# A change to a kernel

A Trainium2 kernel in raw Bass. Each change is traced through the code before it is run; then its result is given, and at the end why.

## The inputs

The reference program's inputs, by name, type and shape:

~~~text
x: float32 [128, 128, 2048]
itok_B_0_15: int32 [128]
itok_B_8_3872: int32 [128]
L0_cond_weights: float32 [16, 128, 128]
L1_cond_log_dt: float32 [128]
L1_cond_C: float32 [128, 64, 2]
L1_cond_log_A_real: float32 [128, 64]
L1_cond_A_imag: float32 [128, 64]
L1_cond_D: float32 [128]
~~~

## The kernel

This version passes the check below. Parts that the changes do not touch are left out, as marked.

~~~python
import concourse.bass as bass
from concourse import mybir
from contextlib import ExitStack
B, H, T = 128, 128, 2048
P = 128
N = 64
NCOND = 16
CHUNK = 256
NSEG = 2
SEG = T // NSEG
NCH = SEG // CHUNK
NBLK = SEG // P
BANK = 512
NQ = SEG // BANK
SLOTS = 4
GROUPS = H // SLOTS
AHEAD = 4
ROWS_FIRST = B + AHEAD
SETUP = 2, 4, 19, 20, 28, 29
ROW_GROUPS = (B - AHEAD) // SLOTS
PAD = 1024
PIECE = 256
COPIES = 16
KROW = P + CHUNK
ROUND = 12582912.0
LOG2E = 1.4426950408889634
LN2 = (0.693359375, -2.12194440e-4)
TWO_PI = (6.28125, 1.9350051879882812e-3, 3.019915981956752e-7)
INV_2PI = 0.15915494309189535
SIN_SCALE = 6.283185
EXP_POLY = [1 / 5040, 1 / 720, 1 / 120, 1 / 24, 1 / 6, 0.5, 1.0, 1.0]
HIGH, LOW = 17, 16
NEXP = HIGH + LOW
NTRIG = 2 * NEXP
COL_P1, COL_P2, COL_Q1, COL_Q2 = 0, HIGH, 2 * HIGH, 2 * HIGH + LOW
COL_M, COL_R, COL_DP = NTRIG, NTRIG + 2, NTRIG + 4
NCOL = NTRIG + 5
HS = 16
C_EYE, C_SWAP, C_ONES, C_TAU, C_OFF, C_EXP, C_DELTA = 0, 128, 256, 384, 384 + NTRIG, 384 + 2 * NTRIG, 384 + 2 * NTRIG + NEXP
NCONST = C_DELTA + CHUNK
def s4d_program(nc, x, cond, length, weights, log_dt, c_in, log_a_real, a_imag, d_in, const_in, out):
    fp32, fp32r, int32, uint8 = mybir.dt.float32, mybir.dt.float32r, mybir.dt.int32, mybir.dt.uint8
    ALU = mybir.AluOpType
    ACT = mybir.ActivationFunctionType
    x1_dram = [nc.dram_tensor(f"x1_scratch{i}", (B, H * SEG + PAD), fp32, kind="Internal").ap() for i in range(NSEG)]
    k_dram = nc.dram_tensor("k_scratch", (H, COPIES, 3 * KROW), fp32, kind="Internal").ap()
    b_dram = nc.dram_tensor("b_scratch", (H, P, 4 * P), fp32, kind="Internal").ap()
    edge_dram = nc.dram_tensor("edge_scratch", (H, P, B), fp32, kind="Internal").ap()
    ctx = ExitStack()
    with ctx:
        def sb(name, shape, dt=fp32):
            return ctx.enter_context(nc.sbuf_tensor(name, shape, dt))
        def sem(name):
            return ctx.enter_context(nc.semaphore(name))
        decay = sb("decay", [P, H, NEXP])
        decay_cols = decay[:, :, :].rearrange("p h k -> p (h k)")
        tile = [decay_cols[:, i * SEG:(i + 1) * SEG] for i in range(SLOTS)]
        row_x = [sb(f"row_x{i}", [P, SEG]) for i in range(SLOTS)]
        row_y = [sb(f"row_y{i}", [P, SEG]) for i in range(SLOTS)]
        u_hi = [sb(f"u_hi{i}", [P, NBLK, B], fp32r) for i in range(2)]
        u_lo = [sb(f"u_lo{i}", [P, NBLK, B], fp32r) for i in range(2)]
        u_odd = [sb(f"u_odd{i}", [P, NBLK // 2, B]) for i in range(2)]
        w_all = sb("w_all", [P, NCOND, P])
        w_sel = [sb(f"w_sel{i}", [P, P]) for i in range(SLOTS)]
        const = sb("const", [P, NCONST])
        eye, swap = const[:, C_EYE:C_EYE + P], const[:, C_SWAP:C_SWAP + P]
        tau, off = const[:, C_TAU:C_TAU + NTRIG], const[:, C_OFF:C_OFF + NTRIG]
        tau_exp, delta = const[:, C_EXP:C_EXP + NEXP], const[:, C_DELTA:C_DELTA + CHUNK]
        cond_sb = sb("cond_sb", [1, NSEG * B], int32)
        len_i = sb("len_i", [P, 1], int32)
        len_f = sb("len_f", [P, 1])
        step_i = decay_cols[:, 0:T].bitcast(int32)
        mask = sb("mask", [P, T], uint8)
        table = sb("table", [P, H, NCOL])
        par = [sb(f"par{i}", [P, NCOL]) for i in range(SLOTS)]
        outer = sb("outer", [P, 2, CHUNK])
        e_mat = [sb(f"e_mat{i}", [P, CHUNK]) for i in range(SLOTS)]
        e_hi = [sb(f"e_hi{i}", [P, CHUNK], fp32r) for i in range(SLOTS)]
        e_lo = [sb(f"e_lo{i}", [P, CHUNK], fp32r) for i in range(SLOTS)]
        halves = sb("halves", [P, N])
        m_mat = [sb(f"m_mat{i}", [P, P]) for i in range(2)]
# ... lines 82 to 85 left out
        b_hi, b_lo = [b[:, 0, :, :] for b in b_mat], [b[:, 1, :, :] for b in b_mat]
        k_rows = [sb(f"k_rows{i}", [COPIES, 3, KROW]) for i in range(2)]
        toep = [sb(f"toep{i}", [P, P]) for i in range(SLOTS)]
        t_hi = [sb(f"t_hi{i}", [P, CHUNK], fp32r) for i in range(SLOTS)]
        t_lo = [sb(f"t_lo{i}", [P, CHUNK], fp32r) for i in range(SLOTS)]
        state = [sb(f"state{i}", [P, P]) for i in range(NCH)]
        edge = [sb(f"edge{i}", [P, P]) for i in range(2)]
        s_hi = [sb(f"s_hi{i}", [P, P], fp32r) for i in range(NCH)]
        s_lo = [sb(f"s_lo{i}", [P, P], fp32r) for i in range(NCH)]
        set_up = ctx.enter_context(ExitStack())
        def early(name, shape):
            return set_up.enter_context(nc.sbuf_tensor(name, shape, fp32))
# ... lines 98 to 111 left out
        set_up.close()
        x_hi = [sb(f"x_hi{i}", [P, SEG], fp32r) for i in range(2)]
        x_lo = [sb(f"x_lo{i}", [P, SEG], fp32r) for i in range(2)]
        w_hi = [sb(f"w_hi{i}", [P, P], fp32r) for i in range(2)]
        w_lo = [sb(f"w_lo{i}", [P, P], fp32r) for i in range(2)]
        bank = [ctx.enter_context(nc.psum_tensor(f"bank{i}", [P, BANK], fp32)) for i in range(8)]
        y_bank, t_bank, s_bank, gen_bank, row_bank = bank[0:2], bank[2:4], bank[4:6], bank[6], bank[7]
        b_part = gen_bank[:, 0:CHUNK].rearrange("p (a n) -> p a n", a=2)
        k_part = gen_bank[:, CHUNK:2 * CHUNK]
        consts_in = sem("consts_in")
        pads_zeroed = sem("pads_zeroed")
        x_loaded = [sem(f"x_loaded{i}") for i in range(SLOTS)]
        w_in = sem("w_in")
        w_ready = sem("w_ready")
        w_picked = sem("w_picked")
        x1_stored = [sem(f"x1_stored{i}") for i in range(SLOTS)]
        row_halved = sem("row_halved")
        row_split = sem("row_split")
        row_made = sem("row_made")
        row_taken = sem("row_taken")
        dve_step = sem("dve_step")
        pool_step = sem("pool_step")
        steps_made = sem("steps_made")
        base_arg = sem("base_arg")
        base_trig = sem("base_trig")
        base_done = sem("base_done")
        turned_done = sem("turned_done")
# ... lines 139 to 147 left out
        gen_made = sem("gen_made")
        b_half = sem("b_half")
# ... lines 150 to 153 left out
        e_split = sem("e_split")
        k_made = sem("k_made")
        k_half = sem("k_half")
        k_ready = sem("k_ready")
        ck_split = sem("ck_split")
# ... lines 159 to 188 left out
        def row_groups(eng, group, *setup):
            group(0)
            for first, last, share in zip((1,) + SETUP, SETUP + (GROUPS,), setup + (None,)):
                with eng.Fori(first, last) as g:
                    group(g)
                if share:
                    share()
            for g in range(GROUPS, ROWS_FIRST // SLOTS):
                group(g)
        def channel_groups(eng, group):
            group(0, 0, True)
            with eng.Fori(1, ROW_GROUPS - 1) as g:
                group(g, 0, True)
            group(ROW_GROUPS - 1, 0, True)
            for g in range(ROW_GROUPS, GROUPS):
                group(g, 0, False)
            with eng.Fori(GROUPS, NSEG * GROUPS - 1) as g:
                group(g, 1, False)
            group(NSEG * GROUPS - 1, 1, False)
        def later(g, j, seg, d):
            k, gd = g * SLOTS + (j + d), g + (j + d) // SLOTS
            if isinstance(g, int):
                if k >= NSEG * H:
                    return None
                seg = k // H
            return seg, k, gd
        def states_before(seg, k):
            return k * NCH if seg == 0 else k * (NCH - 1) + H
        def splits_before(seg, k):
            return k * (NCH - 1) if seg == 0 else k * NCH - H
        def mats_before(seg, k):
            return k * 2 if seg == 0 else k + H
        def e_before(seg, k):
            return k * 3
        block = ctx.enter_context(nc.Block())
        NSETUP = 7
        @block.sync
        def _(sp):
            sp.dma_start(const[:, :], const_in).then_inc(w_in, 16)
            sp.dma_start(w_all[:, :, :], weights.rearrange("k c d -> c k d")).then_inc(w_in, 16)
            for dst, src in ((cond_sb[:, 0:B], cond.rearrange("(a b) -> a b", a=1)),
                             (cond_sb[:, B:2 * B], cond.rearrange("(a b) -> a b", a=1)),
# ... lines 231 to 235 left out
            def load_row(n, j, seg, b):
                if not (isinstance(n, int) and n < SLOTS):
                    sp.wait_ge(row_made, n * NQ - (SLOTS - 1) * NQ)
                sp.dma_start(row_x[j][:, :], x[bass.ds(b, 1), :, seg * SEG:(seg + 1) * SEG].rearrange("a c t -> (a c) t")).then_inc(x_loaded[j], 16)
            def rows(g, seg):
                for j in range(SLOTS):
                    n = g * SLOTS + j
                    load_row(n, j, seg, n if seg == 0 else n - B)
            def load_x1(seg, k, j, gd):
                if isinstance(k, int) and k % H == 0:
                    for i in range(SLOTS):
                        sp.wait_ge(x1_stored[i], 16 * (B // SLOTS) * (seg + 1))
                if not (isinstance(k, int) and k < SLOTS):
                    sp.wait_ge(x2_stored[j], gd * 16)
                sp.dma_start(tile[j], x1_dram[seg][:, bass.ds(k * SEG - seg * H * SEG, SEG)]).then_inc(x1_loaded[j], 16)
            def store_kernel(k, j):
                i = j % 2
                sp.wait_ge(k_ready, k + 1)
                sp.dma_start(k_dram[bass.ds(k, 1), :, :].rearrange("a s w -> (a s) w"), k_rows[i][:, :, :].rearrange("s n w -> s (n w)")).then_inc(k_stored[i], 16)
            def load_toeplitz(seg, k, j, gd):
                if seg == 0:
                    sp.wait_ge(k_stored[j % 2], gd * 32 + (j // 2 + 1) * 16)
                else:
                    sp.wait_ge(y_made, k * NQ - 3 * NQ)
                row = k_dram[bass.ds(k - seg * H, 1), 0:1, 0:1]
                for n, dst, first in ((1, t_hi[j][:, :].bitcast(fp32), 0), (2, t_lo[j][:, :].bitcast(fp32), 0), (0, toep[j][:, :], P)):
                    skewed = bass.AP(row.tensor, row.offset + (n * KROW + first), [[3 * KROW + P // COPIES, COPIES], [1, P // COPIES], [1, CHUNK - first]])
                    sp.dma_start(dst, skewed).then_inc(toep_loaded[j], 16)
            def store_x2(seg, k, j):
                sp.wait_ge(y_taken, k * NQ + NQ)
                sp.dma_start(out[:, bass.ds(k - seg * H, 1), seg * SEG:(seg + 1) * SEG].rearrange("b a t -> b (a t)"), tile[j]).then_inc(x2_stored[j], 16)
            def load_edge(k, j):
                i = j % 2
                if isinstance(k, int) and k < H + 2:
                    sp.wait_ge(edge_saved[i], 16 * (H // 2))
                else:
                    sp.wait_ge(y_made, k * NQ - NQ)
                sp.dma_start(edge[i][:, :], edge_dram[bass.ds(k - H, 1), :, :].rearrange("a n b -> (a n) b")).then_inc(edge_loaded[i], 16)
            def store_b(k, j):
                sp.wait_ge(b_ready, k + 1)
                sp.dma_start(b_dram[bass.ds(k, 1), :, :].rearrange("a s n -> (a s) n"), b_mat[j][:, :, :, :].bitcast(fp32).rearrange("s h a n -> s (h a n)")).then_inc(b_stored[j], 16)
            def load_b(k, j):
                if isinstance(k, int) and k < H + SLOTS:
                    sp.wait_ge(b_stored[j], 16 * GROUPS)
                sp.wait_ge(y_made, k * NQ - 3 * NQ)
                sp.dma_start(b_mat[j][:, :, :, :].bitcast(fp32).rearrange("s h a n -> s (h a n)"), b_dram[bass.ds(k - H, 1), :, :].rearrange("a s n -> (a s) n")).then_inc(b_loaded[j], 16)
            rows(0, 0)
            with sp.Fori(1, SETUP[-1] + 1) as g:
                rows(g, 0)
            sp.wait_ge(pads_zeroed, 2)
            for k in range(2):
                store_kernel(k, k)
                store_b(k, k)
            with sp.Fori(SETUP[-1] + 1, GROUPS) as g:
                rows(g, 0)
# ... lines 291 to 294 left out
            for k in range(2):
                load_x1(0, k, k, 0)
            for n in range(ROWS_FIRST, ROWS_FIRST + 3):
                load_row(n, n % SLOTS, 1, n - B)
            def channels(g, seg, with_rows):
                for j in range(SLOTS):
                    k = g * SLOTS + j
                    after, then, third = (later(g, j, seg, d) for d in (1, 2, 3))
                    j1, j2, j3 = ((j + d) % SLOTS for d in (1, 2, 3))
                    if then:
                        load_x1(then[0], then[1], j2, then[2])
                    if after and after[0] == 0:
                        load_toeplitz(0, k + 1, j1, after[2])
                    if then and then[0] == 1:
                        load_toeplitz(1, k + 2, j2, then[2])
                    if third and third[0] == 1:
                        load_b(k + 3, j3)
                    if with_rows and not (isinstance(g, int) and k + 3 >= B - AHEAD):
                        load_row(k + ROWS_FIRST + 3, j3, 1, k + AHEAD + 3)
                    if then and then[0] == 0:
                        store_kernel(k + 2, j2)
                        store_b(k + 2, j2)
                    if seg == 0:
                        sp.wait_ge(s_ready, states_before(0, k) + NCH)
                        sp.dma_start(edge_dram[bass.ds(k, 1), :, :].rearrange("a n b -> (a n) b"), edge[j % 2][:, :]).then_inc(edge_saved[j % 2], 16)
                    if then and then[0] == 1:
                        load_edge(k + 2, j2)
                    store_x2(seg, k, j)
            channel_groups(sp, channels)
            for j in range(SLOTS):
                sp.wait_ge(x2_stored[j], 16 * NSEG * GROUPS)
        @block.gpsimd
        def _(pool):
            done = [0]
            def link(ins):
                done[0] += 1
                ins.then_inc(pool_step, 1)
                pool.wait_ge(pool_step, done[0])
            for i in range(2):
                pool.memset(k_rows[i][:, :, CHUNK:KROW], 0.0).then_inc(pads_zeroed, 1)
            pool.iota(step_i, [[1, T]], base=0, channel_multiplier=0).then_inc(steps_made, 1)
            pool.wait_ge(turned_kept, 2)
            pool.wait_ge(consts_in, 16 * (NSETUP + 1))
            pool.wait_ge(w_in, 32)
            def bc(ap, k):
                return ap.unsqueeze(2).to_broadcast([P, HS, k])
# ... lines 341 to 362 left out
            def make_e(seg, k, j):
# ... lines 364 to 366 left out
                if seg == 0:
                    pool.tensor_copy(ck[j % 2][:, :], ck_all[:, bass.ds(k, 1), :].rearrange("p a n -> p (a n)"))
                pool.tensor_copy(par[j][:, :], table[:, bass.ds(k - seg * H, 1), :].rearrange("p a k -> p (a k)")).then_inc(par_ready, 1)
                pool.wait_ge(par_ready, k + 1)
                for n, (p0, q0) in enumerate(((COL_P1, COL_Q1), (COL_P2, COL_Q2))):
# ... lines 372 to 375 left out
                pool.wait_ge(e_ready, e_before(seg, k) + 2)
                pool.tensor_tensor(e_mat[j][:, :], outer[:, 0, CHUNK - 1::-1], outer[:, 1, CHUNK - 1::-1], ALU.add).then_inc(e_ready, 1)
            for k in range(SLOTS):
                if k:
# ... lines 380 to 385 left out
            def split_row(m, j):
                i = j % 2
                pool.wait_ge(row_halved, m + 1)
                pool.tensor_tensor(w_lo[i][:, :], w_sel[j][:, :], w_hi[i][:, :].bitcast(fp32), ALU.subtract)
                for at in range(0, SEG, PIECE):
                    cols = slice(at, at + PIECE)
                    last = pool.tensor_tensor(x_lo[i][:, cols], row_x[j][:, cols], x_hi[i][:, cols].bitcast(fp32), ALU.subtract)
                last.then_inc(row_split, 1)
            for m in range(2):
                split_row(m, m)
            def channels(g, with_rows):
                for j in range(SLOTS):
                    make_e(0, g * SLOTS + j, j)
                    if with_rows or j < 2:
                        split_row(g * SLOTS + (j - 2), (j + 2) % SLOTS)
# ... lines 401 to 408 left out
        def _(act):
            def base_sines():
                act.wait_ge(base_arg, 1)
                nc.scalar.activation(trig_out[:, :, :], trig_arg[:, :, :], ACT.Sin, scale=SIN_SCALE).then_inc(base_trig, 1)
            def pick_w(n, j):
                if isinstance(n, int) and n == 0:
                    act.wait_ge(w_ready, 1)
                if not (isinstance(n, int) and n < SLOTS):
                    act.wait_ge(row_made, n * NQ - (SLOTS - 1) * NQ)
                which = act.value_load(cond_sb[0:1, bass.ds(n, 1)], min_val=0, max_val=NCOND - 1)
                nc.scalar.activation(w_sel[j][:, :], w_all[:, bass.ds(which, 1), :].rearrange("c k d -> c (k d)"), ACT.Copy).then_inc(w_picked, 1)
            def halve_x(m, j, q):
                i, n, cols = j % 2, m + ROWS_FIRST, slice(q * BANK, (q + 1) * BANK)
                if q == 0:
                    act.wait_ge(x_loaded[j], n * 4 + (16 - j * 4))
                ins = nc.scalar.activation(x_hi[i][:, cols], row_x[j][:, cols], ACT.Copy)
                if q == NQ - 1:
                    ins.then_inc(row_halved, 1)
            def halve_w(m, j):
                n = m + ROWS_FIRST
                act.wait_ge(row_made, n * NQ - NQ)
                which = act.value_load(cond_sb[0:1, bass.ds(n, 1)], min_val=0, max_val=NCOND - 1)
                w = w_all[:, bass.ds(which, 1), :].rearrange("c k d -> c (k d)")
                nc.scalar.activation(w_sel[j][:, :], w, ACT.Copy)
                nc.scalar.activation(w_hi[j % 2][:, :], w, ACT.Copy)
            def take_row(n, j, q, from_bank):
                if q == 0 and not (isinstance(n, int) and n < SLOTS):
                    act.wait_ge(x1_stored[j], n * 4 - j * 4)
                act.wait_ge(row_made, n * NQ + (q + 1))
                nc.scalar.activation(row_y[j][:, q * BANK:(q + 1) * BANK], from_bank[:, :], ACT.Copy).then_inc(row_taken, 1)
            def store_row(n, j, seg, b):
                act.wait_ge(row_taken, n * NQ + NQ)
                act.dma_start(x1_dram[seg][bass.ds(b, 1), 0:H * SEG].rearrange("a (h t) -> (a h) t", t=SEG), row_y[j][:, :]).then_inc(x1_stored[j], 16)
            def rows(g):
                for j in range(SLOTS):
                    n = g * SLOTS + j
                    for q in range(NQ):
                        take_row(n, j, q, bank[(j % 2) * NQ + q])
                        if q == 0:
                            pick_w(n + 2, (j + 2) % SLOTS)
                    if isinstance(g, int) and g >= GROUPS:
                        store_row(n, j, 1, n - B)
                    else:
                        store_row(n, j, 0, n)
            def keep_parameters():
                act.wait_ge(turned_done, 5)
                for n, dst in enumerate((ar_t[:, :], f_t[:, :], table[:, :, COL_M], table[:, :, COL_M + 1])):
                    last = nc.scalar.activation(dst, bank[4][:, n * P:(n + 1) * P], ACT.Copy)
                last.then_inc(turned_kept, 1)
                nc.scalar.activation(ck_all[:, :, 0], bank[5][:, 0:P], ACT.Copy).then_inc(turned_kept, 1)
            def make_sines(half):
                act.wait_ge(sin_arg, H // HS)
                part = table[:, half * (H // 2):(half + 1) * (H // 2), 0:NTRIG]
                nc.scalar.activation(part, part, ACT.Sin, scale=SIN_SCALE).then_inc(sin_done, 1)
            def halve_k(k, j):
                act.wait_ge(k_made, k + 1)
                row = k_rows[j % 2]
                nc.scalar.activation(row[:, 1, 0:CHUNK].bitcast(fp32r), row[:, 0, 0:CHUNK], ACT.Copy).then_inc(k_half, 1)
            def keep_b(k, j):
                act.wait_ge(gen_made, k + 1)
                if not (isinstance(k, int) and k < SLOTS):
                    act.wait_ge(b_stored[j], k * 4 - j * 4)
                nc.scalar.activation(b_hi[j], b_part, ACT.Copy).then_inc(b_half, 1)
            def halve_e(seg, k, j):
                act.wait_ge(e_ready, e_before(seg, k) + 3)
                nc.scalar.activation(e_hi[j][:, :], e_mat[j][:, :], ACT.Copy).then_inc(e_half, 1)
            def first_matrices(k):
                for e in ((0, 1), (2,))[k]:
                    halve_e(0, e, e)
                halve_k(k, k)
                keep_b(k, k)
            act.wait_ge(consts_in, 16 * (NSETUP + 1))
            pick_w(0, 0)
            pick_w(1, 1)
            row_groups(act, rows, base_sines, keep_parameters, lambda: make_sines(0), lambda: make_sines(1), lambda: first_matrices(0), lambda: first_matrices(1))
            def keep_u(k, j, q):
                act.wait_ge(u_made, k * NQ + (q + 1))
                blocks = t_bank[q][:, :].rearrange("s (k b) -> s k b", b=B)
                nc.scalar.activation(u_odd[j % 2][:, 2 * q:2 * q + 2, :], blocks[:, 1::2, :], ACT.Copy)
                nc.scalar.activation(u_hi[j % 2][:, 4 * q:4 * q + 4, :], blocks, ACT.Copy).then_inc(u_half, 1)
            def keep_s(seg, k, j, c):
                made = states_before(seg, k) + c
                act.wait_ge(s_made, made)
                if c == NCH and not (isinstance(k, int) and k < 2):
                    act.wait_ge(edge_saved[j % 2], k * 8 - j % 2 * 8)
                dst = edge[j % 2] if c == NCH else state[c]
                nc.scalar.activation(dst[:, :], s_bank[j % 2][:, (c - 1) * P:c * P], ACT.Copy).then_inc(s_ready, 1)
                if c < NCH:
                    act.wait_ge(s_ready, made)
                    nc.scalar.activation(s_hi[c][:, :], state[c][:, :], ACT.Copy).then_inc(s_half, 1)
            def halve_edge(k, j, gd):
                act.wait_ge(edge_loaded[j % 2], gd * 32 + (j // 2 + 1) * 16 - 16 * H // 2)
                act.wait_ge(y_made, k * NQ)
                nc.scalar.activation(s_hi[0][:, :], edge[j % 2][:, :], ACT.Copy).then_inc(s_half, 1)
            for q in range(NQ):
                keep_u(0, 0, q)
# ... lines 505 to 507 left out
            def channels(g, seg, with_rows):
                for j in range(SLOTS):
                    k = g * SLOTS + j
                    j1, j2 = (j + 1) % SLOTS, (j + 2) % SLOTS
                    after, then, third = (later(g, j, seg, d) for d in (1, 2, 3))
                    if seg == 1:
                        halve_edge(k, j, g)
                    next_row = with_rows and not (isinstance(g, int) and k + 1 >= B - AHEAD)
                    keep_s(seg, k, j, 1)
                    if next_row:
                        halve_w(k + 1, j1)
                        halve_x(k + 1, j1, 0)
                    if after:
                        keep_u(k + 1, j1, 0)
                    keep_s(seg, k, j, 2)
                    if then and then[0] == 0:
                        halve_k(k + 2, j2)
                    if after:
                        keep_u(k + 1, j1, 1)
                    keep_s(seg, k, j, 3)
                    if then and then[0] == 0:
                        keep_b(k + 2, j2)
                    if with_rows:
                        take_row(k + ROWS_FIRST, j, 0, row_bank)
                    if next_row:
                        halve_x(k + 1, j1, 1)
                    if third:
                        halve_e(third[0], k + 3, (j + 3) % SLOTS)
                    if seg == 0:
                        keep_s(seg, k, j, NCH)
                    if with_rows:
                        take_row(k + ROWS_FIRST, j, 1, row_bank)
                        store_row(k + ROWS_FIRST, j, 1, k + AHEAD)
            channel_groups(act, channels)
        @block.vector
        def _(dve):
            done = [0]
            def link(ins):
                done[0] += 1
                ins.then_inc(dve_step, 1)
                dve.wait_ge(dve_step, done[0])
            v = nc.vector
            dve.wait_ge(w_in, 32)
            v.tensor_tensor(w_all[:, :, :], w_all[:, :, :], eye.unsqueeze(1).to_broadcast([P, NCOND, P]), ALU.add).then_inc(w_ready, 1)
            dve.wait_ge(consts_in, 16 * (NSETUP + 1))
            link(v.tensor_copy(len_f[:, :], len_i[:, :]))
            (are, ar, ai, k, r, t, er, xr, xi, nr, den, rd, qr, qi, c2r, c2i, lr, li, w0, w1, w2) = (base[:, n, :] for n in range(21))
# ... lines 555 to 572 left out
            exp_steps(v, link, er, e4[0:4], ex_i[:, 0:N])
            dve.wait_ge(base_trig, 1)
            link(v.tensor_tensor(xr, er, trig_out[:, 1, :], ALU.mult))
            link(v.tensor_tensor(xi, er, trig_out[:, 0, :], ALU.mult))
# ... lines 577 to 581 left out
            def complex_mult(o_re, o_im, a_re, a_im, b_re, b_im, conj=False):
                link(v.tensor_tensor(w0, a_re, b_re, ALU.mult))
                link(v.tensor_tensor(w1, a_im, b_im, ALU.mult))
                link(v.tensor_tensor(o_re, w0, w1, ALU.add if conj else ALU.subtract))
                link(v.tensor_tensor(w0, a_im, b_re, ALU.mult))
                link(v.tensor_tensor(w1, a_re, b_im, ALU.mult))
                link(v.tensor_tensor(o_im, w0, w1, ALU.subtract if conj else ALU.add))
# ... lines 589 to 595 left out
            for n, (one, two) in enumerate(((ar, ar), (trig_arg[:, 0, :], trig_arg[:, 0, :]), (lr, li), (li, lr), (c2r, c2i))):
# ... lines 597 to 601 left out
                else:
                    v.tensor_copy(turned[:, n, N:P], two).then_inc(base_done, 1)
            dve.wait_ge(steps_made, 1)
            link(v.tensor_scalar(mask[:, :], step_i, len_f[:, 0:1], None, ALU.is_lt))
            v.tensor_tensor(halves[:, :], eye[:, 0:N], swap[:, 0:N], ALU.add).then_inc(halves_made, 1)
            dve.wait_ge(turned_kept, 2)
            v.tensor_tensor(ck_all[:, :, 1], bank[5][:, 0:P], ck_all[:, :, 0].bitcast(fp32), ALU.subtract).then_inc(ck_split, 1)
            for q in range(H // HS):
# ... lines 610 to 612 left out
                exp_steps(v, link, decay_cols[:, q * HS * NEXP:(q + 1) * HS * NEXP], [e[:, :] for e in ex[0:4]], ex_i[:, :])
            dve.sem_inc(decay_done, 1)
            def mats(seg, k, j):
                i, p = j % 2, par[j]
                dve.wait_ge(par_ready, k + 1)
                if seg == 0 and not (isinstance(k, int) and k < 2):
                    dve.wait_ge(gen_made, k - 1)
                if not (isinstance(k, int) and k < 4):
                    dve.wait_ge(y_made, k * NQ - 3 * NQ)
                def pairs(dst, col):
                    return v.tensor_tensor(dst[:, :].rearrange("p (a n) -> p a n", a=2), halves[:, :].unsqueeze(1).to_broadcast([P, 2, N]),
                                           p[:, col:col + 2].unsqueeze(2).to_broadcast([P, 2, N]), ALU.mult)
                pairs(r_mat[j], COL_R).then_inc(mats_ready, 1)
                if seg == 0:
                    pairs(m_mat[i], COL_M).then_inc(mats_ready, 1)
            def keep_k(k, j):
                i = j % 2
                dve.wait_ge(gen_made, k + 1)
                if not (isinstance(k, int) and k < 2):
                    dve.wait_ge(k_stored[i], k * 8 - i * 8)
                v.scalar_tensor_tensor(k_rows[i][:, 0, 0:CHUNK], delta[0:COPIES, CHUNK - 1::-1], par[j][0:COPIES, COL_DP:COL_DP + 1],
                                       k_part[0:COPIES, :], ALU.mult, ALU.add).then_inc(k_made, 1)
            def split_k(k, j):
                row = k_rows[j % 2]
                dve.wait_ge(k_half, k + 1)
                v.tensor_tensor(row[:, 2, 0:CHUNK].bitcast(fp32r), row[:, 0, 0:CHUNK], row[:, 1, 0:CHUNK], ALU.subtract).then_inc(k_ready, 1)
            def split_b(k, j):
                dve.wait_ge(b_half, k + 1)
                v.tensor_tensor(b_lo[j], b_part, b_hi[j].bitcast(fp32), ALU.subtract).then_inc(b_ready, 1)
            def split_e(k, j):
                dve.wait_ge(e_half, k + 1)
                v.tensor_tensor(e_lo[j][:, :], e_mat[j][:, :], e_hi[j][:, :].bitcast(fp32), ALU.subtract).then_inc(e_split, 1)
            def split_u(k, j, q):
                dve.wait_ge(u_half, k * NQ + (q + 1))
                blocks = slice(4 * q, 4 * q + 4)
                v.tensor_tensor(u_lo[j % 2][:, blocks, :], t_bank[q][:, :].rearrange("s (k b) -> s k b", b=B),
                                u_hi[j % 2][:, blocks, :].bitcast(fp32), ALU.subtract).then_inc(u_ready, 1)
            def split_s(seg, k, j, c):
                dve.wait_ge(s_half, splits_before(seg, k) + (c + seg))
                whole = edge[j % 2] if c == 0 else state[c]
                v.tensor_tensor(s_lo[c][:, :], whole[:, :], s_hi[c][:, :].bitcast(fp32), ALU.subtract).then_inc(s_split, 1)
            def take_y(seg, k, j, q):
                dve.wait_ge(y_made, k * NQ + (q + 1))
                dve.sem_inc(y_seen, 1)
                cols = slice(q * BANK, (q + 1) * BANK)
                v.copy_predicated(tile[j][:, cols], mask[:, seg * SEG + q * BANK:seg * SEG + (q + 1) * BANK], y_bank[q][:, :]).then_inc(y_taken, 1)
            dve.wait_ge(pads_zeroed, 2)
            for k in range(2):
                mats(0, k, k)
                split_e(k, k)
            for k in range(2):
                keep_k(k, k)
                split_k(k, k)
                split_b(k, k)
                if k == 0:
                    mats(0, 2, 2)
                    split_e(2, 2)
            for q in range(NQ):
                split_u(0, 0, q)
            def channels(g, seg, with_rows):
                for j in range(SLOTS):
                    k = g * SLOTS + j
                    j1, j2 = (j + 1) % SLOTS, (j + 2) % SLOTS
                    after, then = later(g, j, seg, 1), later(g, j, seg, 2)
                    if seg == 1:
                        split_s(seg, k, j, 0)
                    split_s(seg, k, j, 1)
                    third = later(g, j, seg, 3)
                    if third:
                        mats(third[0], k + 3, (j + 3) % SLOTS)
                    if after:
                        split_u(k + 1, j1, 0)
                    if then and then[0] == 0:
                        keep_k(k + 2, j2)
                    split_s(seg, k, j, 2)
                    if then and then[0] == 0:
                        split_k(k + 2, j2)
                    if after:
                        split_u(k + 1, j1, 1)
                    split_s(seg, k, j, 3)
                    take_y(seg, k, j, 0)
                    if then and then[0] == 0:
                        split_b(k + 2, j2)
                    if third:
                        split_e(k + 3, (j + 3) % SLOTS)
                    take_y(seg, k, j, 1)
            channel_groups(dve, channels)
        @block.tensor
        def _(pe):
            mm = nc.tensor.matmul
            pe.wait_ge(w_in, 32)
            def turn_parameters():
                pe.wait_ge(base_done, 1)
                for n in range(5):
                    nc.tensor.transpose(bank[4 + n // 4][:, (n % 4) * P:(n % 4 + 1) * P], turned[:, n, :], eye).then_inc(turned_done, 1)
            def row_product(n, j, q, to_bank):
                if q == 0:
                    pe.wait_ge(x_loaded[j], n * 4 + (16 - j * 4))
                    pe.wait_ge(w_picked, n + 1)
                if not (isinstance(n, int) and n < 2):
                    pe.wait_ge(row_taken, n * NQ + (q + 1 - 2 * NQ))
                mm(to_bank[:, :], w_sel[j][:, :], row_x[j][:, q * BANK:(q + 1) * BANK], start=True, stop=True).then_inc(row_made, 1)
            def rows(g):
                for j in range(SLOTS):
                    for q in range(NQ):
                        row_product(g * SLOTS + j, j, q, bank[(j % 2) * NQ + q])
            def turn(k, j, q):
                if not (isinstance(k, int) and k == 0):
                    pe.wait_ge(u_ready, k * NQ + (q - 1))
                for n in range(4):
                    at = (4 * q + n) * P
                    ins = nc.tensor.transpose(t_bank[q][:, n * P:(n + 1) * P], tile[j][:, at:at + P], eye)
                ins.then_inc(u_made, 1)
            def make_mats(k, j):
                i = j % 2
                pe.wait_ge(e_ready, e_before(0, k) + 3)
                pe.wait_ge(mats_ready, mats_before(0, k) + 2)
                pe.wait_ge(e_split, k + 1)
                if not (isinstance(k, int) and k == 0):
                    pe.wait_ge(b_ready, k)
                split_mm(k_part, ck[i][:, 0:1].to_broadcast([P, P]), ck[i][:, 1:2].to_broadcast([P, P]), e_hi[j][:, :], e_lo[j][:, :], start=True, stop=True)
                for p in range(2):
                    ins = mm(b_part[:, p, :], e_mat[j][:, p * P:(p + 1) * P], m_mat[i][:, :], start=True, stop=True)
                ins.then_inc(gen_made, 1)
            def split_mm(to, w_hi, w_lo, m_hi, m_lo, start, stop):
                mm(to, w_hi, m_hi, start=start, stop=False, skip_group_check=True)
                mm(to, w_hi, m_lo, start=False, stop=False, skip_group_check=True)
                return mm(to, w_lo, m_hi, start=False, stop=stop, skip_group_check=True)
            def row_in_parts(m, j, q):
                i, cols = j % 2, slice(q * BANK, (q + 1) * BANK)
                if q == 0:
                    pe.wait_ge(row_split, m + 1)
                pe.wait_ge(row_taken, m * NQ + (ROWS_FIRST * NQ + q))
                split_mm(row_bank[:, :], w_hi[i][:, :], w_lo[i][:, :], x_hi[i][:, cols], x_lo[i][:, cols], start=True, stop=True).then_inc(row_made, 1)
            def drive(seg, k, j):
                i, n = j % 2, NCH - seg
                if seg == 0:
                    pe.wait_ge(b_ready, k + 1)
                else:
                    pe.wait_ge(b_loaded[j], k * 4 + (16 - j * 4 - 4 * H))
                pe.wait_ge(u_ready, k * NQ + NQ)
                if not (isinstance(k, int) and k < 2):
                    pe.wait_ge(s_ready, states_before(seg, k - 1))
                u = [a[i][:, :, :].rearrange("s (c p) b -> s c p b", p=2)[:, 0:n, :, :] for a in (u_hi, u_lo)]
                for p in range(2):
                    ins = split_mm(s_bank[i][:, 0:n * P], b_hi[j][:, p, :], b_lo[j][:, p, :], u[0][:, :, p, :], u[1][:, :, p, :],
                                   start=(p == 0), stop=(p == 1))
                if seg == 0:
                    ins.then_inc(s_made, 1)
            def advance(seg, k, j, c):
                if c == 0:
                    pe.wait_ge(edge_loaded[j % 2], k * 8 + (16 - j % 2 * 8 - 8 * H))
                    whole = edge[j % 2]
                else:
                    pe.wait_ge(s_ready, states_before(seg, k) + c)
                    whole = state[c]
                mm(s_bank[j % 2][:, c * P:(c + 1) * P], r_mat[j][:, :], whole[:, :], start=False, stop=True, skip_group_check=True).then_inc(s_made, 1)
            def chunk_columns(c):
                return y_bank[c // 2][:, (c % 2) * CHUNK:(c % 2 + 1) * CHUNK]
            def from_chunk(k, j, c):
                i, y = j % 2, chunk_columns(c)
                split_mm(y, u_hi[i][:, 2 * c, :], u_lo[i][:, 2 * c, :], t_hi[j][:, CHUNK - 1::-1], t_lo[j][:, CHUNK - 1::-1], start=(c % 2 == 0), stop=False)
                mm(y[:, P:CHUNK], u_odd[i][:, c, :], toep[j][:, P - 1::-1], start=False, stop=True, skip_group_check=True)
            def from_state(seg, k, j, c):
                pe.wait_ge(s_split, splits_before(seg, k) + (c + seg))
                ins = split_mm(chunk_columns(c), s_hi[c][:, :], s_lo[c][:, :], e_hi[j][:, CHUNK - 1::-1], e_lo[j][:, CHUNK - 1::-1], start=False, stop=True)
                if c % 2:
                    ins.then_inc(y_made, 1)
            def channels(g, seg, with_rows):
                for j in range(SLOTS):
                    k = g * SLOTS + j
                    j1, j2 = (j + 1) % SLOTS, (j + 2) % SLOTS
                    after, then = later(g, j, seg, 1), later(g, j, seg, 2)
                    drive(seg, k, j)
                    if seg == 1:
                        pe.wait_ge(mats_ready, mats_before(1, k) + 1)
                    pe.wait_ge(toep_loaded[j], k * 12 + (48 - j * 12))
                    pe.wait_ge(e_split, k + 1)
                    for c in range(NCH):
                        if c >= 1 - seg and c < NCH - seg:
                            advance(seg, k, j, c)
                        if c % 2 == 0 and not (isinstance(k, int) and k == 0):
                            pe.wait_ge(y_taken, k * NQ + (c // 2 - 1))
                        from_chunk(k, j, c)
                        if c - 1 >= 1 - seg:
                            from_state(seg, k, j, c - 1)
                        if c == 0 and after:
                            pe.wait_ge(x1_loaded[j1], after[2] * 16 + 16)
                            for q in range(NQ):
                                turn(k + 1, j1, q)
                        if c == 0 and then and then[0] == 0:
                            make_mats(k + 2, j2)
                        if with_rows and c % 2:
                            row_in_parts(k, j, c // 2)
                    from_state(seg, k, j, NCH - 1)
            row_groups(pe, rows, None, turn_parameters, None, None, lambda: make_mats(0, 0), lambda: make_mats(1, 1))
            pe.wait_ge(turned_kept, 2)
            pe.wait_ge(row_taken, ROWS_FIRST * NQ)
            pe.wait_ge(x1_loaded[0], 16)
            for q in range(NQ):
                turn(0, 0, q)
            channel_groups(pe, channels)
_INS = ["x", "itok_B_0_15", "itok_B_8_3872", "L0_cond_weights", "L1_cond_log_dt", "L1_cond_C",
        "L1_cond_log_A_real", "L1_cond_A_imag", "L1_cond_D"]
def _constants(np):
    c = np.zeros((P, NCONST), np.float32)
    rows = np.arange(P)
    c[rows, C_EYE + rows] = 1.0
    c[rows, C_SWAP + (rows + N) % P] = 1.0
    c[:, C_ONES:C_ONES + P] = 1.0
    high, low = 16.0 * np.arange(HIGH), np.arange(LOW)
    c[:, C_TAU:C_TAU + NTRIG] = np.concatenate([high, high, low, low])
# ... lines 825 to 830 left out
def kernel(**inputs):
# ... lines 832 to 836 left out
    for name, a in [(n, np.ascontiguousarray(inputs[n])) for n in _INS] + [("constants", _constants(np))]:
        arrays[f"in_{name}"] = a
        args.append(nc.dram_tensor(f"in_{name}", a.shape, mybir.dt.from_np(a.dtype), kind="ExternalInput").ap())
    out = nc.dram_tensor("out_0", (B, H, T), mybir.dt.float32, kind="ExternalOutput").ap()
# ... lines 841 to 844 left out
~~~

## The check

Each version is built for the chip and then run in the instruction-level simulator with its race detector on. The run must end, and the outputs must be finite and agree with the reference within bounds. A version can fail by a data race, a semaphore race, a deadlock, NaN or inf, wrong values, a read of memory that it has not written, or a refusal by the build. The simulator fills memory that was never written with NaN and refuses most reads of bytes that still belong to an earlier tile.

## Change 1, to the kernel above

~~~diff
--- before.py
+++ after.py
@@ -52,6 +52,9 @@
             return ctx.enter_context(nc.sbuf_tensor(name, shape, dt))
         def sem(name):
             return ctx.enter_context(nc.semaphore(name))
+        views = ExitStack()
+        tile_r = [views.enter_context(nc.sbuf_tensor(f"tile_r{i}", [P, SEG], fp32r)) for i in range(SLOTS)]
+        views.close()
         decay = sb("decay", [P, H, NEXP])
         decay_cols = decay[:, :, :].rearrange("p h k -> p (h k)")
         tile = [decay_cols[:, i * SEG:(i + 1) * SEG] for i in range(SLOTS)]
@@ -66,6 +69,7 @@
         eye, swap = const[:, C_EYE:C_EYE + P], const[:, C_SWAP:C_SWAP + P]
         tau, off = const[:, C_TAU:C_TAU + NTRIG], const[:, C_OFF:C_OFF + NTRIG]
         tau_exp, delta = const[:, C_EXP:C_EXP + NEXP], const[:, C_DELTA:C_DELTA + CHUNK]
+        eye_r = sb("eye_r", [P, P], fp32r)
         cond_sb = sb("cond_sb", [1, NSEG * B], int32)
         len_i = sb("len_i", [P, 1], int32)
         len_f = sb("len_f", [P, 1])
@@ -123,6 +127,7 @@
         x_loaded = [sem(f"x_loaded{i}") for i in range(SLOTS)]
         w_in = sem("w_in")
         w_ready = sem("w_ready")
+        eye_made = sem("eye_made")
         w_picked = sem("w_picked")
         x1_stored = [sem(f"x1_stored{i}") for i in range(SLOTS)]
         row_halved = sem("row_halved")
@@ -304,6 +309,8 @@
                     if then:
                         load_x1(then[0], then[1], j2, then[2])
                     if after and after[0] == 0:
+                        if not (isinstance(k, int) and k == 0):
+                            store_b(k + 1, j1)
                         load_toeplitz(0, k + 1, j1, after[2])
                     if then and then[0] == 1:
                         load_toeplitz(1, k + 2, j2, then[2])
@@ -313,7 +320,6 @@
                         load_row(k + ROWS_FIRST + 3, j3, 1, k + AHEAD + 3)
                     if then and then[0] == 0:
                         store_kernel(k + 2, j2)
-                        store_b(k + 2, j2)
                     if seg == 0:
                         sp.wait_ge(s_ready, states_before(0, k) + NCH)
                         sp.dma_start(edge_dram[bass.ds(k, 1), :, :].rearrange("a n b -> (a n) b"), edge[j % 2][:, :]).then_inc(edge_saved[j % 2], 16)
@@ -426,8 +432,8 @@
                     ins.then_inc(row_halved, 1)
             def halve_w(m, j):
                 n = m + ROWS_FIRST
+                which = act.value_load(cond_sb[0:1, bass.ds(n, 1)], min_val=0, max_val=NCOND - 1)
                 act.wait_ge(row_made, n * NQ - NQ)
-                which = act.value_load(cond_sb[0:1, bass.ds(n, 1)], min_val=0, max_val=NCOND - 1)
                 w = w_all[:, bass.ds(which, 1), :].rearrange("c k d -> c (k d)")
                 nc.scalar.activation(w_sel[j][:, :], w, ACT.Copy)
                 nc.scalar.activation(w_hi[j % 2][:, :], w, ACT.Copy)
@@ -460,10 +466,6 @@
                 act.wait_ge(sin_arg, H // HS)
                 part = table[:, half * (H // 2):(half + 1) * (H // 2), 0:NTRIG]
                 nc.scalar.activation(part, part, ACT.Sin, scale=SIN_SCALE).then_inc(sin_done, 1)
-            def halve_k(k, j):
-                act.wait_ge(k_made, k + 1)
-                row = k_rows[j % 2]
-                nc.scalar.activation(row[:, 1, 0:CHUNK].bitcast(fp32r), row[:, 0, 0:CHUNK], ACT.Copy).then_inc(k_half, 1)
             def keep_b(k, j):
                 act.wait_ge(gen_made, k + 1)
                 if not (isinstance(k, int) and k < SLOTS):
@@ -475,9 +477,10 @@
             def first_matrices(k):
                 for e in ((0, 1), (2,))[k]:
                     halve_e(0, e, e)
-                halve_k(k, k)
                 keep_b(k, k)
             act.wait_ge(consts_in, 16 * (NSETUP + 1))
+            act.wait_ge(w_in, 32)
+            nc.scalar.activation(eye_r[:, :], eye, ACT.Copy).then_inc(eye_made, 1)
             pick_w(0, 0)
             pick_w(1, 1)
             row_groups(act, rows, base_sines, keep_parameters, lambda: make_sines(0), lambda: make_sines(1), lambda: first_matrices(0), lambda: first_matrices(1))
@@ -520,17 +523,15 @@
                     if after:
                         keep_u(k + 1, j1, 0)
                     keep_s(seg, k, j, 2)
-                    if then and then[0] == 0:
-                        halve_k(k + 2, j2)
                     if after:
                         keep_u(k + 1, j1, 1)
                     keep_s(seg, k, j, 3)
-                    if then and then[0] == 0:
-                        keep_b(k + 2, j2)
                     if with_rows:
                         take_row(k + ROWS_FIRST, j, 0, row_bank)
                     if next_row:
                         halve_x(k + 1, j1, 1)
+                    if then and then[0] == 0:
+                        keep_b(k + 2, j2)
                     if third:
                         halve_e(third[0], k + 3, (j + 3) % SLOTS)
                     if seg == 0:
@@ -632,6 +633,10 @@
                     dve.wait_ge(k_stored[i], k * 8 - i * 8)
                 v.scalar_tensor_tensor(k_rows[i][:, 0, 0:CHUNK], delta[0:COPIES, CHUNK - 1::-1], par[j][0:COPIES, COL_DP:COL_DP + 1],
                                        k_part[0:COPIES, :], ALU.mult, ALU.add).then_inc(k_made, 1)
+            def halve_k(k, j):
+                row = k_rows[j % 2]
+                dve.wait_ge(k_made, k + 1)
+                v.tensor_copy(row[:, 1, 0:CHUNK].bitcast(fp32r), row[:, 0, 0:CHUNK]).then_inc(k_half, 1)
             def split_k(k, j):
                 row = k_rows[j % 2]
                 dve.wait_ge(k_half, k + 1)
@@ -662,6 +667,7 @@
                 split_e(k, k)
             for k in range(2):
                 keep_k(k, k)
+                halve_k(k, k)
                 split_k(k, k)
                 split_b(k, k)
                 if k == 0:
@@ -686,9 +692,11 @@
                         keep_k(k + 2, j2)
                     split_s(seg, k, j, 2)
                     if then and then[0] == 0:
-                        split_k(k + 2, j2)
+                        halve_k(k + 2, j2)
                     if after:
                         split_u(k + 1, j1, 1)
+                    if then and then[0] == 0:
+                        split_k(k + 2, j2)
                     split_s(seg, k, j, 3)
                     take_y(seg, k, j, 0)
                     if then and then[0] == 0:
@@ -721,7 +729,7 @@
                     pe.wait_ge(u_ready, k * NQ + (q - 1))
                 for n in range(4):
                     at = (4 * q + n) * P
-                    ins = nc.tensor.transpose(t_bank[q][:, n * P:(n + 1) * P], tile[j][:, at:at + P], eye)
+                    ins = nc.tensor.transpose(t_bank[q][:, n * P:(n + 1) * P].bitcast(fp32r), tile_r[j][:, at:at + P], eye_r[:, :])
                 ins.then_inc(u_made, 1)
             def make_mats(k, j):
                 i = j % 2
@@ -809,6 +817,7 @@
             pe.wait_ge(turned_kept, 2)
             pe.wait_ge(row_taken, ROWS_FIRST * NQ)
             pe.wait_ge(x1_loaded[0], 16)
+            pe.wait_ge(eye_made, 1)
             for q in range(NQ):
                 turn(0, 0, q)
             channel_groups(pe, channels)
~~~

### Trace

1. The hunks, in order.
- `tile_r[0..3]`: fp32r `[P, SEG]` tensors, allocated and released by `views.close()` before `decay`.
- `eye_r`: new fp32r `[P, P]` tensor; new semaphore `eye_made`.
- SP `channels`: `store_b(k + 2, j2)` becomes `store_b(k + 1, j1)`, skipped for k = 0; touches `b_ready`, `b_stored`, `b_mat`, `b_dram`.
- ACT `halve_w`: `value_load` of `cond_sb` moves above the `row_made` wait.
- ACT loses `halve_k` and its two calls; touches `k_made`, `k_half`, `k_rows`.
- ACT gains `wait_ge(w_in, 32)` and a copy of `eye` into `eye_r`.
- ACT `keep_b(k + 2, j2)` moves behind `take_row` and `halve_x`; touches `gen_bank`, `b_half`.
- DVE gains `halve_k`; `split_k` moves behind `split_u(k + 1, j1, 1)`.
- PE `turn` reads `tile_r[j]` and `eye_r` and writes `t_bank[q]` as fp32r; PE waits on `eye_made`.

2. Who writes `eye_r` before its first read? ACT copies `eye` after `w_in` reaches 32, the total of the two DMAs `const` and `w_all`. PE runs `pe.wait_ge(eye_made, 1)` ahead of `turn(0, 0, 0)`. One increment exists, so the wait has one meaning. `eye_r` adds 512 bytes a partition; the space total cannot be formed, since lines 82 to 85 and 98 to 111 are left out.

3. Where does `tile_r` lie? Four tensors of 1024 × 4 bytes take 16384 bytes. `decay` takes 128 × 33 × 4 = 16896 bytes and is the first allocation after the release. The intent is that `tile_r[i]` covers the bytes of `tile[i] = decay_cols[:, i * SEG:(i + 1) * SEG]`. Whether the addresses match is the allocator's matter and is not printed.

4. Who writes under the name `tile_r`? The name occurs twice: at the allocation and as the input of the transpose in `turn`. `load_x1` still has `sp.dma_start(tile[j], x1_dram[seg]...)`, and `take_y` still has `v.copy_predicated(tile[j][:, cols], ...)`. Both go through `decay`, as do `pool.iota(step_i, ...)` and the DVE `exp_steps` on `decay_cols`. So `turn(0, 0, 0)` reads `tile_r[0][:, 0:128]`, a released tensor that no instruction writes. If the addresses match, the bytes were last written as `decay`, and the simulator refuses a read of bytes that belong to another tile. If they do not match, the bytes are unwritten or belong to some other tensor. Either way the read is of the kind that the check rejects. The timing is sound, since `pe.wait_ge(x1_loaded[0], 16)` precedes it; the fault is ownership, and it holds on every schedule.

5. Is there a precedent that keeps reuse legal? `set_up.close()` releases the `early` tensors, which are used afterwards, and `x_hi`, `x_lo`, `w_hi`, `w_lo` take their place. There each name is written before it is read: `trig_out` by `base_sines`, `x_hi` by `halve_x`. This shows that the builder accepts a released handle as an operand. It gives no cover to a name with no writer.

6. Are the new operands legal? The transpose has fp32r input, fp32r identity and an fp32r view of the PSUM output. The Trainium skill, PSUM — Partial Sum Buffer, states that a transpose writes the input dtype uncast and that PSUM writes want 4-byte dtypes; fp32r fits both. Whether the build demands that fp32r input come from an instruction with fp32r output, the Trainium skill does not say. The DVE copy into `row[:, 1, 0:CHUNK].bitcast(fp32r)` is SBUF to SBUF, with the output form of `split_k`.

7. `halve_k` on DVE: are the same-engine reads guarded? `keep_k(0, 0)` raises `k_made` to 1; `halve_k` waits for `k_made >= 1` and raises `k_half` to 1; `split_k` waits for `k_half >= 1`. For k = 64 the loop runs channel 66 and both waits are 67; the last is channel 127 with 128. The removed ACT block held only the `k_made` wait, which moves along. Overwriting `row[:, 1]` while `store_kernel` reads it is barred by `dve.wait_ge(k_stored[i], k * 8 - i * 8)` in `keep_k`: channel 2 waits for 16, the store of channel 0.

8. Did the removed ACT wait order anything else? In `first_matrices`, ACT waited for `k_made` before `keep_b`, so DVE's read of `k_part` finished before ACT's read of `b_part`. Both lie in `gen_bank`. Now `keep_k(0, 0)` and `keep_b(0, 0)` each wait only for `gen_made >= 1`. The same skill page states that two engines on one bank and quadrant collide, reads against reads and disjoint columns included. `k_part[0:COPIES]` is in quadrant 0, and `b_part` spans all four. No printed wait separates the two for k = 0 or k = 1. This pair comes in set-up, at row groups 28 and 29, before `turn(0, 0, 0)`. Whether the detector counts two PSUM reads as a conflict is not stated; the `y_seen` increment in `take_y` has its waiter in no printed line.

9. The same pair in the loop. ACT's `keep_b(k + 2)` now follows `take_row(k + ROWS_FIRST, j, 0, row_bank)`, which waits for `row_in_parts(k, j, 0)` at c = 1. PE has passed only `from_state(..., 0)` there, skipped in segment 0. ACT's `keep_s(3)` needs `advance(2)`, which follows `from_state(1)` only at c = 2 after it. DVE's `keep_k(k + 2)` lies after `split_s(1)` and before `split_s(2)`, and only `from_state(2)` at c = 3 waits for that. So the loop pair is also without a semaphore chain, though apart in time.

10. `store_b` counts. Set-up stores channels 0 and 1. Trip k = 0 is skipped as an integer; k = 1 stores 2 with `b_ready >= 3`; k = 126 stores 127; at k = 127 `after[0]` is 1. Each slot gets 32 stores, matching `16 * GROUPS`. `keep_b(6, 2)` waits for `b_stored[2] >= 24 - 8 = 16`, the store of channel 2, issued in SP trip 1; `keep_b(4, 0)` waits for 16 from set-up. A cycle? `store_b(k + 1)` needs `split_b(k + 1)` from DVE trip k − 1, while `load_toeplitz(0, k + 1)` behind it is first needed in PE trip k + 1. None forms.

11. The later `keep_b`: `split_b(k + 2)` waits on `b_half`, and PE needs `b_ready >= k + 3` in `make_mats(k + 3)` of trip k + 1. `take_row` and `halve_x` in front depend on PE trip k at c = 1 and on `x_loaded`, and neither waits on `take_y(k, 1)`. The moved `value_load` reads `cond_sb`, covered by ACT's early `consts_in` wait.

12. Weighing. The semaphore counts and moved stores hold. The read of `tile_r[0]` in `turn(0, 0, 0)` has no writer under that name and is met on every schedule. The unordered ACT and DVE reads of `gen_bank` come earlier in program order, but they are two reads, and their report depends on the detector and perhaps on overlap. A refusal of the fp32r transpose at build time rests on nothing printed. The certain fault ranks first, the bank conflict a close second. The forecast is a refused read of bytes that belong to `decay`.

Verdict before the run: it reads memory that it has not written, or goes out of bounds (chance of passing: 14 in 100).

### Result

The version failed with a data race.

~~~text
PsumBankConflict: PSUM bank conflict (core 0): Activation READ(bank6) and the earlier DVE READ(bank6) both use PSUM bank 6, partitions 0-31, and nothing orders them: the earlier instruction is DVE instruction #294 and engine Activation is only synchronized with DVE instructions through #290.
Prior Instruction I-4707 : DVE TensorScalarPtr wait:S[gen_made]>=1 out=[dt.float32@k_rows0_set:[[1152, 16], [1, 256]]] in=[dt.float32@const_set+804:[[805, 16], [-1, 256]], dt.float32@par0_set+70:[[71, 16], [1, 1]], dt.float32@bank6_set+256:[[512, 16], [1, 256]]] op0=AluOpType.mult reverse0=False op1=AluOpType.add reverse1=False apply_transpose=False is_tensor_scalar_addr=False is_scalar_tensor_tensor=True is_tensor_tensor_scan=False negate_second_output=False  update:S[k_made]++1
Current Instruction I-2485 : ACT Activation wait:S[gen_made]>=1 out=[dt.float32r@b_mat0_set:[[512, 128], [1, 256]]] in=[dt.float32@bank6_set:[[512, 128], [1, 256]], 0, 1, 0] func=ActivationFunctionType.Copy  update:S[b_half]++1
~~~

## Trying a fix

Step 8 found it: Activation's `keep_b(0, 0)` (I-2485) and DVE's `keep_k(0, 0)` (I-4707, #294) read bank6, partitions 0-31, after only `gen_made`; ACT knows DVE through #290. A `k_made` wait in `keep_b` covers set-up and step 9's loop.

~~~diff
--- before.py
+++ after.py
@@ -471,4 +471,5 @@
                 if not (isinstance(k, int) and k < SLOTS):
                     act.wait_ge(b_stored[j], k * 4 - j * 4)
+                act.wait_ge(k_made, k + 1)
                 nc.scalar.activation(b_hi[j], b_part, ACT.Copy).then_inc(b_half, 1)
             def halve_e(seg, k, j):
~~~

`keep_k(k, j)` raises `k_made` to k + 1 before ACT reads `b_part`, and DVE's wait in `halve_k` orders later increments. No cycle forms: DVE reaches `keep_k` before the `split_b` that needs `b_half`, and `keep_k` needs only `gen_made` and an older kernel store. No space is added. The remaining risk is `tile_r`, first read in `turn(0, 0, 0)`, which the stopped run may have hidden; if addresses match and the simulator goes by bytes, it passes. Chance of passing: 82 in 100.

The patched version passed the check.

The run confirms the cure, for set-up and loop alike, and that `tile_r` hid no second fault; the patched version was not run on a chip. The wait gives up the overlap of the two reads, which had to go. The try's "`keep_k` needs only `gen_made` and an older kernel store" names only its own waits. In the loop `keep_k(k + 2)` also stands behind `split_s(seg, k, j, 1)`, `mats` for channel k + 3 and `split_u(k + 1, j1, 0)`. The ACT copies that the two splits need come before `keep_b(k + 2, j2)`; `mats` also needs Pool's `par_ready`, whose code is partly left out, so there the passing run is what shows that nothing deadlocks. The other hunks passed together, none proven alone. No printed line needs the same mend.

## Why change 1 failed

The rule is in the Trainium skill, PSUM — Partial Sum Buffer: two engines may not use one bank and quadrant at once, reads against reads and disjoint columns included. Before the change ACT ran `halve_k(k, k)` ahead of `keep_b(k, k)`, and its `act.wait_ge(k_made, k + 1)` held ACT until `keep_k` had completed. A chip would be harmed: an overlap raises `PSUM_COLLISION`, and colliding reads mostly return wrong data.

The trace in hindsight. Step 8 found the cause but left it open: "Whether the detector counts two PSUM reads as a conflict is not stated". The skill page it had just cited makes read against read a hardware error, and with no wait the pair is unordered on every schedule.

Step 12 ranked "The certain fault ranks first", although step 8 had placed the pair before `turn(0, 0, 0)`, so it is met first in any case.

Step 4 is false: "Either way the read is of the kind that the check rejects". It assumed that the simulator, which refuses most reads of bytes that belong to another tile, also refuses this one, the input of the transpose in `turn`. The patched version keeps `tile_r` unchanged, so that read is accepted, and its right values imply that `tile_r` overlays `decay`.

Step 9's finding holds, but its words put `advance(2)` after `from_state(1)`, which is the wrong way round. In segment 0 `drive`, `advance(1)` and `advance(2)` each raise `s_made` once, so `keep_s(3)` needs only `advance(2)`, which PE issues at c = 2 ahead of `from_state(1)`. The failing run stopped at the set-up pair and did not test its finding that the loop pair has no chain.

To carry over. When an instruction moves to another engine, list the waits that leave with it and check what they ordered for the next instructions on the old engine. Two engines reading one PSUM bank and quadrant need a semaphore between them, even on disjoint columns.
